# PSUM bank reassignment in the layer-1 attention phase: a deeper score ring, with the small transposes moved into the shared work banks

A Trainium2 kernel in raw Bass, reviewed for correctness before it was run.

## The reference

~~~python
import numpy as np
import jax
import jax.numpy as jnp
def _softmax(x, axis=-1):
    return jax.nn.softmax(x, axis=axis)
def _gelu(x):
    return jax.nn.gelu(x, approximate=True)
def _silu(x):
    return jax.nn.silu(x)
def _sigmoid(x):
    return jax.nn.sigmoid(x)
def _layernorm(x, axis=-1, eps=1e-05):
    m = jnp.mean(x, axis=axis, keepdims=True)
    v = jnp.var(x, axis=axis, keepdims=True)
    return (x - m) / jnp.sqrt(v + eps)
def _scatter_add(tgt, idx, src, axis=0):
    return tgt.at[idx].add(src)
def _segment_sum(src, seg, n):
    return jax.ops.segment_sum(src, seg, n)
kernel_name = 'mk_recurrent_d2_jaxref_r4_da5a5f'
def setup_inputs(seed: int=0):
    np.random.seed(seed)
    _w = jnp.asarray
    def _L0_attn_setup():
        import jax, jax.numpy as jnp
        import numpy as np
        HEADS = 16
        DIM_HEAD = 64
        B, T, C = (4, 512, 256)
        def apply_rope(x):
            d = x.shape[-1]
            seq_len = x.shape[1]
            inv_freq = 1.0 / 10000.0 ** (jnp.arange(0, d, 2, dtype=jnp.float32) / d)
            pos = jnp.arange(seq_len, dtype=jnp.float32)
            ang = pos[:, None] * inv_freq[None, :]
            sin = jnp.sin(ang)[None]
            cos = jnp.cos(ang)[None]
            x1, x2 = (x[..., 0::2], x[..., 1::2])
            rot = jnp.stack([x1 * cos - x2 * sin, x1 * sin + x2 * cos], axis=-1)
            return rot.reshape(x.shape)
        key = jax.random.key(seed)
        ks = jax.random.split(key, 6)
        inner = HEADS * DIM_HEAD
        w = 0.02
        return {'x': jax.random.normal(ks[0], (B, T, C), dtype=jnp.float32), 'Wq': jax.random.normal(ks[1], (C, inner), dtype=jnp.float32) * w, 'Wk': jax.random.normal(ks[2], (C, inner), dtype=jnp.float32) * w, 'Wv': jax.random.normal(ks[3], (C, inner), dtype=jnp.float32) * w, 'Wo': jax.random.normal(ks[4], (inner, C), dtype=jnp.float32) * w, 'bo': jnp.zeros((C,), dtype=jnp.float32)}
    _L0_attn_in = _L0_attn_setup()
    def _L0_ffn_setup():
        import jax, jax.numpy as jnp
        import numpy as np
        DIM = 256
        HIDDEN = 768
        SCALE = 1.0 / 127.0
        def _dequant(w_int, dtype):
            return w_int.astype(dtype) * jnp.asarray(SCALE, dtype)
        key = jax.random.key(seed)
        k_x, k_g, k_u, k_d = jax.random.split(key, 4)
        x = jax.random.normal(k_x, (4, 512, DIM), dtype=jnp.float32)
        w_gate = jax.random.randint(k_g, (HIDDEN, DIM), -127, 128, dtype=jnp.int32)
        w_up = jax.random.randint(k_u, (HIDDEN, DIM), -127, 128, dtype=jnp.int32)
        w_down = jax.random.randint(k_d, (DIM, HIDDEN), -127, 128, dtype=jnp.int32)
        return {'x': x, 'w_gate': w_gate, 'w_up': w_up, 'w_down': w_down}
    _L0_ffn_in = _L0_ffn_setup()
    def _L1_attn_setup():
        import jax, jax.numpy as jnp
        import numpy as np
        EMBED_DIM = 256
        NUM_HEADS = 16
        HEAD_DIM = EMBED_DIM // NUM_HEADS
        key = jax.random.key(seed)
        ks = jax.random.split(key, 9)
        s = 1.0 / np.sqrt(EMBED_DIM)
        mk = lambda k: jax.random.uniform(k, (EMBED_DIM, EMBED_DIM), jnp.float32, -s, s)
        bk = lambda k: jax.random.uniform(k, (EMBED_DIM,), jnp.float32, -s, s)
        return {'input_tensor': jax.random.normal(ks[0], (4, 512, EMBED_DIM), jnp.float32), 'wq': mk(ks[1]), 'bq': bk(ks[2]), 'wk': mk(ks[3]), 'bk_': bk(ks[4]), 'wv': mk(ks[5]), 'bv': bk(ks[6]), 'wo': mk(ks[7]), 'bo': bk(ks[8])}
    _L1_attn_in = _L1_attn_setup()
    def _L1_ffn_setup():
        import jax, jax.numpy as jnp
        import numpy as np
        D_MODEL = 256
        D_FF = 704
        N_EXPERTS = 8
        key = jax.random.key(seed)
        k_in, k1, k2, k3 = jax.random.split(key, 4)
        scale = 0.02
        inputs = jax.random.normal(k_in, (4, N_EXPERTS * 512, D_MODEL), dtype=jnp.float32)
        w1 = jax.random.normal(k1, (N_EXPERTS, D_MODEL, D_FF), dtype=jnp.float32) * scale
        w3 = jax.random.normal(k3, (N_EXPERTS, D_MODEL, D_FF), dtype=jnp.float32) * scale
        w2 = jax.random.normal(k2, (N_EXPERTS, D_FF, D_MODEL), dtype=jnp.float32) * scale
        return {'inputs': inputs, 'w1': w1, 'w3': w3, 'w2': w2}
    _L1_ffn_in = _L1_ffn_setup()
    _d = {'L0_attn_x': _L0_attn_in['x'], 'L0_attn_Wq': _L0_attn_in['Wq'], 'L0_attn_Wk': _L0_attn_in['Wk'], 'L0_attn_Wv': _L0_attn_in['Wv'], 'L0_attn_Wo': _L0_attn_in['Wo'], 'L0_attn_bo': _L0_attn_in['bo'], 'L0_ffn_w_gate': _L0_ffn_in['w_gate'], 'L0_ffn_w_up': _L0_ffn_in['w_up'], 'L0_ffn_w_down': _L0_ffn_in['w_down'], 'L1_attn_wq': _L1_attn_in['wq'], 'L1_attn_bq': _L1_attn_in['bq'], 'L1_attn_wk': _L1_attn_in['wk'], 'L1_attn_bk_': _L1_attn_in['bk_'], 'L1_attn_wv': _L1_attn_in['wv'], 'L1_attn_bv': _L1_attn_in['bv'], 'L1_attn_wo': _L1_attn_in['wo'], 'L1_attn_bo': _L1_attn_in['bo'], 'L1_ffn_w1': _L1_ffn_in['w1'], 'L1_ffn_w3': _L1_ffn_in['w3'], 'L1_ffn_w2': _L1_ffn_in['w2']}
    _x0 = _d['L0_attn_x']
    _d['L0_attn_x'] = jax.random.normal(jax.random.fold_in(jax.random.key(seed), 1), (8, 512, 256), dtype=_x0.dtype)
    del _x0
    return _d
def reference(L0_attn_x, L0_attn_Wq, L0_attn_Wk, L0_attn_Wv, L0_attn_Wo, L0_attn_bo, L0_ffn_w_gate, L0_ffn_w_up, L0_ffn_w_down, L1_attn_wq, L1_attn_bq, L1_attn_wk, L1_attn_bk_, L1_attn_wv, L1_attn_bv, L1_attn_wo, L1_attn_bo, L1_ffn_w1, L1_ffn_w3, L1_ffn_w2):
    def _L0_attn_ref(x, Wq, Wk, Wv, Wo, bo):
        import jax, jax.numpy as jnp
        import numpy as np
        HEADS = 16
        DIM_HEAD = 64
        B, T, C = (4, 512, 256)
        def apply_rope(x):
            d = x.shape[-1]
            seq_len = x.shape[1]
            inv_freq = 1.0 / 10000.0 ** (jnp.arange(0, d, 2, dtype=jnp.float32) / d)
            pos = jnp.arange(seq_len, dtype=jnp.float32)
            ang = pos[:, None] * inv_freq[None, :]
            sin = jnp.sin(ang)[None]
            cos = jnp.cos(ang)[None]
            x1, x2 = (x[..., 0::2], x[..., 1::2])
            rot = jnp.stack([x1 * cos - x2 * sin, x1 * sin + x2 * cos], axis=-1)
            return rot.reshape(x.shape)
        b, t, c = x.shape
        h, d = (HEADS, DIM_HEAD)
        scale = d ** (-0.5)
        def split_heads(z):
            return z.reshape(b, t, h, d).transpose(0, 2, 1, 3).reshape(b * h, t, d)
        q = split_heads(x @ Wq)
        k = split_heads(x @ Wk)
        v = split_heads(x @ Wv)
        q = apply_rope(q)
        k = apply_rope(k)
        sim = jnp.einsum('bid,bjd->bij', q, k) * scale
        causal = jnp.tril(jnp.ones((t, t), dtype=bool))
        sim = jnp.where(causal[None], sim, -jnp.inf)
        attn = jax.nn.softmax(sim, axis=-1)
        out = jnp.einsum('bij,bjd->bid', attn, v)
        out = out.reshape(b, h, t, d).transpose(0, 2, 1, 3).reshape(b, t, h * d)
        return out @ Wo + bo
    def _L0_ffn_ref(x, w_gate, w_up, w_down):
        import jax, jax.numpy as jnp
        import numpy as np
        DIM = 256
        HIDDEN = 768
        SCALE = 1.0 / 127.0
        def _dequant(w_int, dtype):
            return w_int.astype(dtype) * jnp.asarray(SCALE, dtype)
        wg = _dequant(w_gate, x.dtype)
        wu = _dequant(w_up, x.dtype)
        wd = _dequant(w_down, x.dtype)
        gate = jnp.einsum('bsd,hd->bsh', x, wg)
        up = jnp.einsum('bsd,hd->bsh', x, wu)
        h = jax.nn.silu(gate) * up
        return jnp.einsum('bsh,dh->bsd', h, wd)
    def _L1_attn_ref(input_tensor, wq, bq, wk, bk_, wv, bv, wo, bo):
        import jax, jax.numpy as jnp
        import numpy as np
        EMBED_DIM = 256
        NUM_HEADS = 16
        HEAD_DIM = EMBED_DIM // NUM_HEADS
        B, S, E = input_tensor.shape
        H, D = (NUM_HEADS, HEAD_DIM)
        q = input_tensor @ wq.T + bq
        k = input_tensor @ wk.T + bk_
        v = input_tensor @ wv.T + bv
        q = q.reshape(B, S, H, D).transpose(0, 2, 1, 3)
        k = k.reshape(B, S, H, D).transpose(0, 2, 1, 3)
        v = v.reshape(B, S, H, D).transpose(0, 2, 1, 3)
        scores = jnp.einsum('bhsd,bhtd->bhst', q, k) / jnp.sqrt(jnp.float32(D))
        attn = jax.nn.softmax(scores, axis=-1)
        out = jnp.einsum('bhst,bhtd->bhsd', attn, v)
        out = out.transpose(0, 2, 1, 3).reshape(B, S, E)
        return out @ wo.T + bo
    def _L1_ffn_ref(inputs, w1, w3, w2):
        import jax, jax.numpy as jnp
        import numpy as np
        D_MODEL = 256
        D_FF = 704
        N_EXPERTS = 8
        B, T, D = inputs.shape
        E = w1.shape[0]
        C = T // E
        x = inputs.reshape(B, E, C, D)
        gate = jnp.einsum('becd,edf->becf', x, w1)
        up = jnp.einsum('becd,edf->becf', x, w3)
        h = jax.nn.silu(gate) * up
        out = jnp.einsum('becf,efd->becd', h, w2)
        return out.reshape(B, T, D)
    x = L0_attn_x
    xn = _layernorm(x, axis=-1)
    s = _L0_attn_ref(xn, L0_attn_Wq, L0_attn_Wk, L0_attn_Wv, L0_attn_Wo, L0_attn_bo)
    g = _silu(_L0_ffn_ref(xn, L0_ffn_w_gate, L0_ffn_w_up, L0_ffn_w_down))
    x = x + s * g
    xn = _layernorm(x, axis=-1)
    s = _L1_attn_ref(xn, L1_attn_wq, L1_attn_bq, L1_attn_wk, L1_attn_bk_, L1_attn_wv, L1_attn_bv, L1_attn_wo, L1_attn_bo)
    g = _silu(_L1_ffn_ref(xn, L1_ffn_w1, L1_ffn_w3, L1_ffn_w2))
    x = x + s * g
    return x
_drawn_inputs = setup_inputs
def setup_inputs(seed=0):
    import zlib
    import numpy as np
    out = dict(_drawn_inputs(seed))
    spreads = {'L0_attn_bo': (0.0, 0.1)}
    factors = {'L1_attn_wq': 8.0,
     'L1_attn_bq': 8.0,
     'L1_attn_wk': 8.0,
     'L1_attn_wv': 8.0,
     'L1_attn_bv': 8.0,
     'L1_attn_wo': 8.0,
     'L1_attn_bo': 32.319,
     'L1_ffn_w1': 8.0,
     'L1_ffn_w3': 8.0,
     'L1_ffn_w2': 8.0,
     'L1_attn_bk_': 8.0}
    for name, (base, spread) in spreads.items():
        noise = np.random.default_rng([zlib.crc32(name.encode()), seed]).standard_normal(out[name].shape)
        drawn = base * np.exp(spread * noise) if base else spread * noise
        out[name] = jnp.asarray(drawn.astype(out[name].dtype))
    for name, factor in factors.items():
        out[name] = (out[name] * factor).astype(out[name].dtype)
    return out
~~~

## The kernel before

This version passed the check below.

Parts that the change does not touch are left out, as marked.

~~~python
from contextlib import ExitStack
import numpy as np
import concourse.bass as bass
from concourse import mybir
from concourse.alu_op_type import AluOpType as ALU
ACT = mybir.ActivationFunctionType
AXX = mybir.AxisListType.X
F32 = mybir.dt.float32
F32R = mybir.dt.float32r
BF16 = mybir.dt.bfloat16
I32 = mybir.dt.int32
P = 128
B, T, C = 8, 512, 256
NT = T // P
NC = C // P
EPS = 1e-5
H0, D0 = 16, 64
NP0 = H0 // 2
PC0 = 6 * D0
F0 = 768
NF0 = F0 // P
DEQ = 1.0 / 127.0
# ... lines 23 to 30 left out
CE = T // E1
SOFF = [0, 128, 384, 768]
PTOFF = [0, 512, 1024, 896]
NEG = -1.0e30
# ... lines 35 to 41 left out
class Mem:
    def __init__(self, nc, ctx):
        self.nc, self.ctx = nc, ctx
    def sb(self, name, shape, dt=F32):
        return self.ctx.enter_context(self.nc.sbuf_tensor(name, shape, dt))
    def ps(self, name, shape, dt=F32):
        return self.ctx.enter_context(self.nc.psum_tensor(name, shape, dt))
    def sem(self, name):
        return self.ctx.enter_context(self.nc.semaphore(name))
def setup_constants(nc, m, c):
# ... lines 52 to 55 left out
    with nc.Block() as block:
        @block.gpsimd
        def _(pool):
            pool.memset(c.ident[:], 0.0).then_inc(set_done, 1)
            pool.memset(c.identb[:], 0.0).then_inc(set_done, 1)
            pool.memset(c.maskb[:], 0.0).then_inc(set_done, 1)
# ... lines 62 to 68 left out
def load_layer0(nc, m, c, io):
# ... lines 70 to 80 left out
    with ExitStack() as ctx:
# ... lines 82 to 107 left out
        with nc.Block() as block:
# ... lines 109 to 123 left out
            def _(act):
                for i in range(NC):
# ... lines 126 to 128 left out
                    act.mul(o[:, :, 0:2 * D0], v[:, :, 0:2 * D0], 1.0 / 8.0).then_inc(hi_done, 1)
                    act.copy(o[:, :, 2 * D0:], v[:, :, 2 * D0:]).then_inc(hi_done, 1)
                act.wait_ge(wo_in, 16)
                act.copy(c.wo_hi[:], wo_raw[:]).then_inc(hi_done, 1)
                act.wait_ge(wg_in, 16)
                act.copy(flat(c.wg), wg_int[:]).then_inc(int_cast, 1)
                act.wait_ge(wu_in, 16)
                act.copy(flat(c.wu), wu_int[:]).then_inc(int_cast, 1)
                act.wait_ge(aggr_done, B * NT)
                act.wait_ge(eps_set, 1)
                act.activation(dev[:], aggr[:, :, 1], ACT.Sqrt, bias=eps[:]).then_inc(dev_done, 1)
                act.wait_ge(wd_in, 16)
                act.copy(flat(c.wd), wd_int[:]).then_inc(int_cast, 1)
                act.wait_ge(int_cast, 3)
            @block.vector
# ... lines 144 to 168 left out
def layer0(nc, m, c, io):
    with ExitStack() as ctx:
# ... lines 171 to 235 left out
        SLOT = (3, 0, 3, 0)
        FOUR = (3, 0, 1, 2)
        HALF = (slice(0, D0), slice(D0, 2 * D0))
# ... lines 239 to 242 left out
        with nc.Block() as block:
# ... lines 244 to 271 left out
            def _(pe):
# ... lines 273 to 277 left out
                def gate_up(b):
                    for f in range(NF0):
                        for j, wt in enumerate((c.wg, c.wu)):
                            bank = (3 + 2 * f + j) % 4
                            if f < 2:
                                pe.wait_ge(so_done, NT * b + 2 * f + j + 1)
                                if f == 0:
                                    pe.wait_ge(rope_mult, NT * NP0 * b + 3 + j)
# ... lines 286 to 319 left out
                def scores(n, h):
                    pe.wait_ge(k_stacked[h], 32 * n + 32)
                    for i in range(NT):
# ... lines 323 to 329 left out
                        for m in (i - 1, i) if i % 2 else ():
                            bank, at = score(m)
                            pe.matmul(sc[:, bank, at + m * P:at + (m + 1) * P], c.identb[:], c.maskb[:],
                                      start=False, stop=(m > 0)).then_inc(s_done, 1)
                def turn_p(n, h, j):
                    if j == 2 - 2 * h:
# ... lines 336 to 343 left out
                def weigh(n, hp):
# ... lines 345 to 352 left out
                    mm.then_inc(av_done, 1)
                def pair(b, hp, slot="project", turn=True, first=False):
                    n = b * NP0 + hp
                    if first:
# ... lines 357 to 472 left out
            def _(act):
                def exps(n, h, tiles=range(NT)):
                    for i in tiles:
                        act.wait_ge(max_done, 8 * n + 4 * h + (2, 2, 3, 4)[i])
                        bank, at = score(i)
                        act.activation(pr[:, h, SOFF[i]:SOFF[i] + (i + 1) * P], sc[:, bank, at:at + (i + 1) * P], ACT.Exp,
                                       bias=nmax[:, h, i:i + 1], accum_out=rsum[:, h, i:i + 1]).then_inc(exp_done, 1)
                def turn_x(b):
                    for k in range(NC):
                        act.wait_ge(xn_turned, NC * b + k + 1)
                        act.copy(xt_hi[:, k, :], w[:, SLOT[k], :]).then_inc(xt_hi_done, 1)
                def take_v(n, hp, i, bank):
                    act.wait_ge(proj_done, NT * n + i + 1)
                    act.copy(v_ring[:, hp % 4 * NT + i, :], w[:, bank, 4 * D0:PC0]).then_inc(v_done, 1)
                def take_qk(n, h, banks=w):
                    own, other = HALF[h], HALF[1 - h]
                    act.wait_ge(qk_turned, 2 * n + 2)
                    act.copy(qs[own, h, :], banks[own, 1, :]).then_inc(stack_hi, 1)
                    act.wait_ge(qk_turned, 2 * n + 3)
                    act.copy(k1[own, h, :], banks[own, 2, :]).then_inc(stack_hi, 1)
                def take_o(n, hp):
                    act.wait_ge(av_done, n + 2)
                    act.copy(ho_hi[:, bass.ds(hp, 1), :].rearrange("p o t -> p (o t)"), po[:, :]).then_inc(o_hi_done, 1)
                def take_p(n):
                    for turn, (bank, at, width) in enumerate(((3, 1024, 256), (1, 0, 512), (2, 512, 512))):
                        act.wait_ge(p_turned, 6 * n + turn + 1)
                        act.copy(pt[:, 0, at:at + width], w[:, bank, 0:width]).then_inc(pt_a_copied, 1)
                def pair(b, hp, slot="project", turn=True, first=False):
                    n = b * NP0 + hp
                    ahead = (n + 2, hp + 2) if slot == "project" else (n + 1, 0)
# ... lines 503 to 521 left out
                def row(b, last=False):
                    n = b * NP0
                    for f in range(NF0 + 1):
# ... lines 525 to 529 left out
                        if f > 0:
                            act.wait_ge(hid_done, NF0 * b + f)
                            act.copy(ho_hi[:, f - 1, :], hid[:, (f - 1) % 2, :]).then_inc(hid_hi_done, 1)
                    take_qk(n, 0, sc)
                    for i in range(2):
# ... lines 535 to 539 left out
                    for i in range(NT):
                        act.wait_ge(down_done, NT * b + i + 1)
                        act.copy(gate[:, i, :], w[:, FOUR[i], 0:C]).then_inc(g_done, 1)
                    pair(b, 0, first=True)
                    for hp in range(1, NP0 - 2):
# ... lines 545 to 549 left out
                    act.activation(gate[:], gate[:], ACT.Silu, scale=DEQ).then_inc(gate_done, 1)
                act.copy(nmax[:, 0, 0:1], c.ident[:, 0:1]).then_inc(exp_done, 4)
                turn_x(0)
                for i in range(NT):
# ... lines 554 to 557 left out
            def _(dve):
# ... lines 559 to 568 left out
                def maxima(n, h):
                    for i in range(NT):
                        bank, at = score(i)
                        dve.wait_ge(s_done, 8 * n + 4 * h + (2, 2, 3, 4)[i])
                        dve.tensor_reduce(nmax[:, h, i:i + 1], sc[:, bank, at:at + (i + 1) * P], AXX, ALU.max,
                                          negate=True).then_inc(max_done, 1)
                def take_p(n):
                    for j, (at, width) in enumerate(((0, 512), (512, 512), (1024, 256))):
# ... lines 577 to 597 left out
                def take_o(n, hp):
                    dve.wait_ge(o_hi_done, n + 1)
                    at = bass.ds(hp, 1)
                    dve.tensor_tensor(ho_lo[:, at, :].rearrange("p o t -> p (o t)"), po[:, :],
                                      ho_hi[:, at, :].bitcast(F32).rearrange("p o t -> p (o t)"), ALU.subtract).then_inc(o_lo_done, 1)
                def pair(b, hp, slot="project", turn=True, first=False):
                    n = b * NP0 + hp
                    ahead = n + 2 if slot == "project" else n + 1
# ... lines 606 to 628 left out
                def row(b, first=False, last=False):
# ... lines 630 to 659 left out
                    for i in range(NT):
                        dve.wait_ge(wo_done, NT * b + i + 1)
                        if i > 1:
                            dve.wait_ge(mul_done, NT * b + i - 1)
                            dve.wait_ge(x1_ready, NT * b + i - 1)
                        dve.tensor_tensor(so[:, i % 2, :], w[:, FOUR[i], 0:C], c.bo[:], ALU.add).then_inc(so_done, 1)
                norm(0)
                turn_x(0)
# ... lines 668 to 675 left out
            def _(pool):
# ... lines 677 to 699 left out
                def row(b, last=False):
# ... lines 701 to 708 left out
                    for i in range(NT):
                        pool.wait_ge(so_done, NT * b + i + 5)
                        pool.wait_ge(gate_done, b + 1)
                        pool.tensor_tensor(so[:, i % 2, :], so[:, i % 2, :], gate[:, i, :], ALU.mult).then_inc(mul_done, 1)
# ... lines 713 to 738 left out
def rest_z(dve, c, n, s, src):
    dve.wait_ge(c.zt_hi_done, 2 * n + s + 1)
    dve.scalar_tensor_tensor(out=c.zt[:, 1, s, :], in0=src, scalar=c.bz[:, 2 * s + n % 2:2 * s + n % 2 + 1],
                             in1=c.zt[:, 0, s, :].bitcast(F32), op0=ALU.add, op1=ALU.subtract).then_inc(c.zt_lo_done, 1)
def store_z(sp, c, io, n):
    for s, parts in enumerate(((0, 1, 0), (0, 0, 1))):
        sp.wait_ge(c.zt_hi_done, 2 * n + s + 1)
        sp.wait_ge(c.zt_lo_done, 2 * n + s + 1)
        for r, part in enumerate(parts):
            sp.dma_start(io.z1[n % 2, s, :, r], c.zt[:, part, s, :].bitcast(F32)).then_inc(c.z_stored, 16)
def experts(nc, c, io):
    with ExitStack() as ctx:
# ... lines 751 to 759 left out
        SPLIT = 3
# ... lines 761 to 811 left out
        with nc.Block() as block:
# ... lines 813 to 862 left out
            def _(pool):
                pool.memset(c.sel[2 * S3:P], 0.0).then_inc(sel_set, 1)
                pool.wait_ge(sel_set, 1)
                for row in (0, 2):
# ... lines 867 to 876 left out
            def _(act):
                def split(e, u, part):
                    if part == 0:
                        act.wait_ge(down_done, NT * (e - 1))
                    if part < 2:
                        act.wait_ge(w13_in, 48 * e + 48)
                        act.copy((w1h, w3h)[part][u][:], (r1, r3)[part][:]).then_inc(hi13, 1)
                    else:
                        act.wait_ge(w2_in, 48 * e + 48)
                        act.copy(w2h[u][:], r2[:]).then_inc(hi2, 1)
                def split_attention(part):
                    if part == 0:
# ... lines 889 to 891 left out
                    elif part == 1:
                        act.copy(c.w1h0[:, :, C:], r1[:, :, C:]).then_inc(a_hi_done, 1)
                    else:
                        act.copy(c.w2h0[:, 0:NC, :], r2[:, 0:NC, :]).then_inc(a_hi_done, 1)
                def ffn(e, u, last=False):
                    for f in range(NF1 + 1):
# ... lines 898 to 903 left out
                        if f > 0:
                            act.wait_ge(hid_done, NF1 * e + f)
                            part = rows_of(f - 1)
                            act.copy(hh[part, f - 1, :], hid[part, (f - 1) % 2, :]).then_inc(hid_hi_done, 1)
                        if f in (1, 3, 5):
                            if last:
# ... lines 910 to 923 left out
                def turned_hi(b):
                    for k in range(NC):
                        act.wait_ge(xn_turned, NC * b + k + 1)
                        act.copy(c.xt1_hi[:, k, b * T:(b + 1) * T], dn[:, b % 2 * NC + k, :]).then_inc(xt_hi_done, 1)
                act.wait_ge(aggr_done, B * NT)
                act.wait_ge(eps_set, 1)
                act.activation(dev[:], aggr[:, :, 1], ACT.Sqrt, bias=eps[:]).then_inc(dev_done, 1)
                act.wait_ge(rstd_done, 2)
                for b in range(B):
# ... lines 933 to 941 left out
                    if b == SPLIT:
                        act.wait_ge(w13_in, 48)
                        act.copy(w1h[0][:], r1[:]).then_inc(hi13, 1)
                        act.copy(w3h[0][:], r3[:]).then_inc(hi13, 1)
                turned_hi(B - 1)
                act.wait_ge(w2_in, 48)
                act.copy(w2h[0][:], r2[:]).then_inc(hi2, 1)
                for e in range(E1):
                    ffn(e, e % 2, last=e == E1 - 1)
# ... lines 951 to 1024 left out
            def _(pe):
                def tokens(xt, k, e):
                    return xt[:, k, :].rearrange("p (b e k) -> p b e k", b=B, e=E1)[:, :, bass.ds(e, 1), :].rearrange("p b o k -> p b (o k)")
                def ffn(e, u, last=False):
# ... lines 1029 to 1066 left out
                    for i in range(NT):
                        a = hh[:, f, i * P:(i + 1) * P]
                        pe.matmul(dn[:, i, 0:C], a, w2h[u][:, f, :], start=False, stop=False)
                        pe.matmul(dn[:, i, 0:C], a, w2l[u][:, f, :], start=False, stop=True).then_inc(down_done, 1)
                for b in range(B):
                    pe.wait_ge(xn_act, NT // 2 * (b + 1))
# ... lines 1073 to 1083 left out
def attention1(nc, c, io):
    HG = H1 // NG1
    with ExitStack() as ctx:
        t = Mem(nc, ctx)
        wq_hi, wq_lo, wo_hi, wo_lo = c.w1h0, c.w1l0, c.w2h0, c.w2l0
        bv, bo, sel = c.bv1, c.bo1, c.sel
        xs_hi, xs_lo = (t.sb(n, [P, 2, NC, T], F32R) for n in ("xs_hi", "xs_lo"))
        x1 = t.sb("x1_sb", [P, NT, C])
        g1 = t.sb("g1_sb", [P, NT, C])
        vn = t.sb("vn", [P, NT, C])
        qb = t.sb("qb", [P, NG1, 2, T], F32R)
        kb = t.sb("kb", [P, NG1, HG, T], F32R)
        vs = t.sb("vs", [P, NT, H1, 2 * D1])
        pt = t.sb("pt1", [P, 2, HG, NT, T])
        nm = t.sb("nm", [P, 2, NT, HG])
        sn = t.sb("sn", [P, NT, 4, 2 * D1], F32R)
        ou = t.sb("ou", [P, T])
        inv = t.sb("inv", [P, NT, HG, 1])
        on = t.sb("on", [P, NT, C])
        ot_hi, ot_lo = (t.sb(n, [P, NC, T], F32R) for n in ("ot_hi", "ot_lo"))
        so = t.sb("so1", [P, 2, C])
        ps = t.ps("ps", [P, 2, 512])
        pst = t.ps("pst", [P, 2, 512])
        po = t.ps("po1", [P, 512])
        pn = t.ps("pn", [P, 512])
        w = t.ps("w1a", [P, 2, 512])
        sn_hi_done = t.sem("a_sn_hi_done")
        xs_in = [t.sem(f"a_xs_in{r}") for r in range(2)]
        xg_in = t.sem("a_xg_in")
        x_stored = t.sem("a_x_stored")
        x_done = t.sem("a_x_done")
        zs_set = t.sem("a_zs_set")
        sel_copied = t.sem("a_sel_copied")
        vs_set = t.sem("a_vs_set")
        kz_dve = t.sem("a_kz_dve")
        kz_pool = t.sem("a_kz_pool")
        vp_done = t.sem("a_vp_done")
        vn_done = t.sem("a_vn_done")
        stack_in = [t.sem(f"a_stack_in{g}") for g in range(NG1)]
        s_done = t.sem("a_s_done")
        max_done = t.sem("a_max_done")
        sn_done = t.sem("a_sn_done")
        n_turned = t.sem("a_n_turned")
        n_dve = t.sem("a_n_dve")
        n_act = t.sem("a_n_act")
        st_done = t.sem("a_st_done")
        exp_done = t.sem("a_exp_done")
        vs_done = t.sem("a_vs_done")
        av_done = t.sem("a_av_done")
        ou_done = t.sem("a_ou_done")
        o_turned = t.sem("a_o_turned")
        inv_done = t.sem("a_inv_done")
        on_done = t.sem("a_on_done")
        on_turned = t.sem("a_on_turned")
        ot_hi_done = t.sem("a_ot_hi_done")
        ot_lo_done = t.sem("a_ot_lo_done")
        out_done = t.sem("a_out_done")
        so_done = t.sem("a_so_done")
        mul_done = t.sem("a_mul_done")
        Z_PE, Z_ACT, Z_DVE = ((0, 2), (2, 0)), ((0, 3), (2, 1)), ((1, 1), (2, 2))
        V_PE, V_DVE = ((1, 0), (1, 3), (2, 1), (2, 3)), ((1, 1), (2, 0), (2, 2), (3, 0))
        O_PE, O_DVE = ((0, 2), (1, 1), (2, 0), (2, 3)), ((0, 3), (1, 2), (2, 1), (3, 0))
        with nc.Block() as block:
            @block.sync
            def _(sp):
                def load_xs(b):
                    sp.dma_start(xs_hi[:, b % 2].bitcast(F32), io.xt1_hi[:, :, bass.ds(b * T, T)]).then_inc(xs_in[b % 2], 16)
                    sp.dma_start(xs_lo[:, b % 2].bitcast(F32), io.xt1_lo[:, :, bass.ds(b * T, T)]).then_inc(xs_in[b % 2], 16)
                def load_xg(b):
                    for dst, src in ((x1, io.x1), (g1, io.gate1)):
                        sp.dma_start(dst[:], src[bass.ds(b, 1)].rearrange("o (t p) c -> p (o t) c", p=P)).then_inc(xg_in, 16)
                def store(b):
                    sp.wait_ge(x_done, NT * b + NT + 2)
                    sp.dma_start(io.out[bass.ds(b, 1)].rearrange("o (t p) c -> p (o t) c", p=P), x1[:]).then_inc(x_stored, 16)
                    sp.wait_ge(x_stored, 16 * b + 16)
                def load_stacks(q):
                    n, g = q // 2, q % NG1
                    sp.wait_ge(c.z_stored, 96 * n + 96)
                    if q < NG1:
                        sp.wait_ge(kz_pool, g + 1)
                    else:
                        sp.wait_ge(st_done, 16 * (q - NG1) + 16)
                    heads = slice(g % 2 * HG * D1, (g % 2 + 1) * HG * D1)
                    zq, zk = (io.z1[n % 2, s, heads].rearrange("(a e d) r t -> e (d r) a t", e=2, d=D1) for s in range(2))
                    for e in range(2):
                        rows = slice(e * S3, (e + 1) * S3)
                        sp.dma_start(qb[rows, g].bitcast(F32), zq[e]).then_inc(stack_in[g], 16)
                        sp.dma_start(kb[rows, g].rearrange("p (a e) t -> p e a t", e=2)[:, e].bitcast(F32), zk[e]).then_inc(stack_in[g], 16)
                def store_half(b, u):
                    if b > 0:
# ... lines 1174 to 1201 left out
            def _(pool):
                pool.sem_inc(x_done, 2)
                pool.memset(kb[0:2 * S3, 0, HG // 2:HG].bitcast(F32), 0.0).then_inc(kz_pool, 1)
                for g in range(1, NG1):
                    pool.memset(kb[0:2 * S3, g].bitcast(F32), 0.0).then_inc(kz_pool, 1)
                pool.memset(sn[:].bitcast(F32), 0.0).then_inc(zs_set, 1)
                pool.memset(vs[:], 0.0).then_inc(vs_set, 1)
                pool.wait_ge(vs_set, 1)
                pool.memset(vs[:, :, :, D1:D1 + 1], 1.0).then_inc(vs_set, 1)
                def finish(b):
                    for i in range(NT):
                        pool.wait_ge(so_done, NT * b + i + 1)
                        if i == 0:
                            pool.wait_ge(xg_in, 32 * b + 32)
# ... lines 1216 to 1221 left out
            def _(pe):
                def project_half(b, u, s):
                    bank = w[:, s, :]
                    if s == 0:
                        pe.wait_ge(xs_in[b % 2], 32 * (b // 2) + 32)
                    if b == 0:
                        pe.wait_ge(vn_done, NT // 2 + s + 1)
                    elif u == 1 and b == 1:
                        pe.wait_ge(vn_done, NT * b + NT // 2 + s + 1)
                    elif u == 1:
                        pe.wait_ge(ot_lo_done, NC * (b - 2) + s + 1)
                    elif b < 3:
                        pe.wait_ge(c.zt_lo_done, 2 * (2 * b - 1) + s + 1)
                    else:
                        pe.wait_ge(so_done, NT * (b - 3) + NT // 2 + s + 1)
                    project_z(pe, c, 2 * b + u, s, bank, (xs_hi[:, b % 2], xs_lo[:, b % 2]))
                def project_v(b, i):
                    if i > 1:
                        pe.wait_ge(vn_done, NT * b + i - 1)
                    elif b > 0:
                        pe.wait_ge(c.zt_lo_done, 4 * b + i + 1)
                    else:
                        pe.wait_ge(xs_in[0], 32)
                    for k in range(NC):
                        xh, xl = (a[:, b % 2, k, i * P:(i + 1) * P] for a in (xs_hi, xs_lo))
                        pe.matmul(w[:, i % 2, 0:C], xh, wq_hi[:, k, 2 * C:], start=(k == 0), stop=False)
                        pe.matmul(w[:, i % 2, 0:C], xh, wq_lo[:, k, 2 * C:], start=False, stop=False)
                        mm = pe.matmul(w[:, i % 2, 0:C], xl, wq_hi[:, k, 2 * C:], start=False, stop=(k == NC - 1))
                    mm.then_inc(vp_done, 1)
                def score(q, g, h, i):
                    if h == 0 and i == 0:
                        pe.wait_ge(stack_in[g], 64 * (q // NG1) + 64)
                    n = 16 * q + 4 * h + i
                    pe.wait_ge(max_done, n)
                    pe.matmul(ps[:, i % 2, :], qb[0:2 * S3, g, h // 2, i * P:(i + 1) * P], kb[0:2 * S3, g, h, :],
                              start=True, stop=True).then_inc(s_done, 1)
                def score_t(q, g, h, i):
                    if h == 0 and i == 0:
                        pe.wait_ge(n_dve, q + 1)
                        pe.wait_ge(n_act, q + 1)
                    n = 16 * q + 4 * h + i
                    pe.wait_ge(exp_done, n)
                    pe.matmul(pst[:, i % 2, :], kb[:, g, h, i * P:(i + 1) * P], qb[:, g, h // 2, :],
                              start=True, stop=True).then_inc(st_done, 1)
                def weigh(q, g, kt, rows_done):
                    if kt == 0:
                        pe.wait_ge(exp_done, 16 * q + 17)
                        pe.wait_ge(ou_done, q)
                        pe.wait_ge(vs_done, rows_done)
                    for h in range(HG):
                        mm = pe.matmul(po[2 * D1 * h:2 * D1 * (h + 1), :], vs[:, kt, g * HG + h, :], pt[:, g % 2, h, kt, :],
                                       start=(kt == 0), stop=(kt == NT - 1))
                    if kt == NT - 1:
                        mm.then_inc(av_done, 1)
                def turn_n(q):
                    pe.wait_ge(sn_done, q + 1)
                    if not isinstance(q, int) or q > 3:
                        pe.wait_ge(on_done, q - 2)
                    for i in range(NT):
                        mm = pe.transpose(pn[:, i * P:(i + 1) * P], sn[:, i].rearrange("p a b -> p (a b)").bitcast(F32), c.ident[:])
                    mm.then_inc(n_turned, 1)
                def turn_o(q, n_turns):
                    pe.wait_ge(ou_done, q + 1)
                    pe.wait_ge(n_dve, n_turns)
                    pe.wait_ge(n_act, n_turns)
                    for i in range(NT):
                        mm = pe.transpose(pn[:, i * P:(i + 1) * P], ou[:, i * P:(i + 1) * P], c.ident[:])
                    mm.then_inc(o_turned, 1)
                def turn_on(b, k):
                    if k == 0:
                        pe.wait_ge(on_done, NG1 * b + NG1)
                    if b < B - 2:
                        pe.wait_ge(vn_done, NT * (b + 2) + NT // 2 + k + 1)
                    else:
                        pe.wait_ge(so_done, NT * (b - 1) + NT // 2 + k + 1)
                    for i in range(NT):
                        mm = pe.transpose(w[:, k, i * P:(i + 1) * P], on[:, i, k * P:(k + 1) * P], c.ident[:])
                    mm.then_inc(on_turned, 1)
                def out_project(b, i):
                    if i < 2:
                        pe.wait_ge(ot_lo_done, NC * b + NC)
                        if b < B - 2:
                            pe.wait_ge(c.zt_lo_done, 4 * (b + 2) + 2 + i + 1)
                    else:
                        pe.wait_ge(so_done, NT * b + i - 1)
                    for k in range(NC):
                        oh, ol = (a[:, k, i * P:(i + 1) * P] for a in (ot_hi, ot_lo))
                        pe.matmul(w[:, i % 2, 0:C], oh, wo_hi[:, k, :], start=(k == 0), stop=False)
                        pe.matmul(w[:, i % 2, 0:C], oh, wo_lo[:, k, :], start=False, stop=False)
                        mm = pe.matmul(w[:, i % 2, 0:C], ol, wo_hi[:, k, :], start=False, stop=(k == NC - 1))
                    mm.then_inc(out_done, 1)
                def group(b, g, first=False, last=False):
                    q = NG1 * b + g
                    more1, more2 = (not (last and g + n >= NG1) for n in (1, 2))
                    back1, back2 = (not (first and g < n) for n in (1, 2))
                    for h in range(HG):
                        for i in range(NT):
                            if h < HG - 1 and more1:
                                score(q + 1, (g + 1) % NG1, h + 1, i)
                            elif h == HG - 1 and more2:
                                score(q + 2, (g + 2) % NG1, 0, i)
                            score_t(q, g, h, i)
                            if g % 2 == 0 and (h, i) in Z_PE and not last:
                                project_half(b + 1, g // 2, Z_PE.index((h, i)))
                            if g == 1 and (h, i) in V_PE and not last:
                                project_v(b + 1, V_PE.index((h, i)))
                            if g == 3 and (h, i) in O_PE and not first:
                                out_project(b - 1, O_PE.index((h, i)))
                            if h == 1 and i == 2 and back2:
# ... lines 1331 to 1346 left out
                for b in range(B):
                    for g in range(NG1):
                        group(b, g, first=b == 0, last=b == B - 1)
                q = NG1 * B - 1
                for kt in range(NT):
                    weigh(q, NG1 - 1, kt, B)
                for g in (q - 1, q):
                    pe.wait_ge(on_done, g)
                    turn_o(g, q + 1)
                for k in range(NC):
                    turn_on(B - 1, k)
                for i in range(NT):
                    out_project(B - 1, i)
            @block.vector
            def _(dve):
                def maximum(q, g, h, i):
                    if h == 0 and i == 0 and not (isinstance(q, int) and q < 2):
                        dve.wait_ge(sn_done, q - 1)
                    dve.wait_ge(s_done, 16 * q + 4 * h + i + 1)
                    dve.tensor_reduce(nm[:, g % 2, i, h:h + 1], ps[:, i % 2, :], AXX, ALU.max, negate=True).then_inc(max_done, 1)
                def split_n(q, g):
                    dve.wait_ge(max_done, 16 * q + 17)
                    dve.wait_ge(n_turned, q)
                    v = nm[:, g % 2].rearrange("p t (a b) -> p t a b", a=2)
                    dve.tensor_copy(sn[:, :, 0:2, 0:2], v).then_inc(sn_hi_done, 1)
                    dve.wait_ge(sn_hi_done, q + 1)
                    dve.tensor_tensor(sn[:, :, 0:2, 2:4], v, sn[:, :, 0:2, 0:2].bitcast(F32), ALU.subtract).then_inc(sn_done, 1)
                def take_n(q, g):
                    dve.wait_ge(n_turned, q + 1)
                    dve.tensor_copy(qb[2 * S3:P, g, 0, :], pn[0:2 * D1, :]).then_inc(n_dve, 1)
                def take_o(q, g):
                    dve.wait_ge(o_turned, q + 1)
                    v = pn[:].rearrange("p (t h d) -> p t h d", t=NT, h=HG)
                    dve.reciprocal(inv[:], v[:, :, :, D1:D1 + 1]).then_inc(inv_done, 1)
                    dve.wait_ge(inv_done, q + 1)
                    dve.tensor_tensor(on[:, :, g * HG * D1:(g + 1) * HG * D1].rearrange("p t (h d) -> p t h d", h=HG),
                                      v[:, :, :, 0:D1], inv[:].to_broadcast([P, NT, HG, D1]), ALU.mult).then_inc(on_done, 1)
                def take_v(b, i):
                    dve.wait_ge(vp_done, NT * b + i + 1)
                    if b > 0:
                        dve.wait_ge(vs_done, b)
                    dve.tensor_tensor(vn[:, i, :], w[:, i % 2, 0:C], bv[:], ALU.add).then_inc(vn_done, 1)
                def split_ot(b, k):
                    dve.wait_ge(ot_hi_done, NC * b + k + 1)
                    dve.tensor_tensor(ot_lo[:, k, :], w[:, k, :], ot_hi[:, k, :].bitcast(F32), ALU.subtract).then_inc(ot_lo_done, 1)
                def take_out(b, i):
                    dve.wait_ge(out_done, NT * b + i + 1)
                    dve.wait_ge(x_done, NT * b + i + 1)
                    dve.tensor_tensor(so[:, i % 2, :], w[:, i % 2, 0:C], bo[:], ALU.add).then_inc(so_done, 1)
                def group(b, g, first=False, last=False):
                    q = NG1 * b + g
                    more1, more2 = (not (last and g + n >= NG1) for n in (1, 2))
                    back2 = not (first and g < 2)
                    for h in range(HG):
                        if h == HG - 1 and more1:
                            split_n(q + 1, g + 1)
                        for i in range(NT):
# ... lines 1404 to 1418 left out
                            if h == HG - 1 and i == 1 and more1:
                                take_n(q + 1, (g + 1) % NG1)
                dve.memset(kb[0:2 * S3, 0, 0:HG // 2].bitcast(F32), 0.0).then_inc(kz_dve, 1)
                dve.memset(inv[:], 0.0).then_inc(max_done, 1)
                dve.wait_ge(zs_set, 1)
                for h in range(HG):
# ... lines 1425 to 1432 left out
                    maximum(1, 1, 0, i)
                take_n(0, 0)
                for b in range(B):
                    for g in range(NG1):
                        group(b, g, first=b == 0, last=b == B - 1)
                for q in (NG1 * B - 2, NG1 * B - 1):
                    take_o(q, q % NG1)
                for k in range(NC):
                    split_ot(B - 1, k)
                for i in range(NT):
                    take_out(B - 1, i)
            @block.scalar
            def _(act):
                def exps(q, g, h, i):
                    act.wait_ge(st_done, 16 * q + 4 * h + i + 1)
                    act.activation(pt[:, g % 2, h, i, :], pst[:, i % 2, :], ACT.Exp).then_inc(exp_done, 1)
                def take_n(q, g):
                    act.wait_ge(n_turned, q + 1)
                    act.copy(qb[2 * S3:P, g, 1, :], pn[2 * D1:4 * D1, :]).then_inc(n_act, 1)
                def take_o(q):
                    act.wait_ge(av_done, q + 1)
                    act.wait_ge(o_turned, q)
                    act.copy(ou[:], po[:]).then_inc(ou_done, 1)
                def pass_v(b):
                    act.wait_ge(vn_done, NT * b + NT)
                    act.wait_ge(av_done, NG1 * b)
                    act.copy(vs[:, :, :, 0:D1], vn[:].rearrange("p t (h d) -> p t h d", d=D1)).then_inc(vs_done, 1)
                def turn_on(b, k):
                    act.wait_ge(on_turned, NC * b + k + 1)
                    act.copy(ot_hi[:, k, :], w[:, k, :]).then_inc(ot_hi_done, 1)
                def group(b, g, first=False, last=False):
                    q = NG1 * b + g
                    more1 = not (last and g + 1 >= NG1)
                    back2 = not (first and g < 2)
                    for h in range(HG):
                        if h == 0 and g == 1 and not first:
                            pass_v(b)
                        for i in range(NT):
                            exps(q, g, h, i)
                            if h == 0 and i == 0 and back2:
                                take_o(q - 2)
                            if g % 2 == 0 and (h, i) in Z_ACT and not last:
                                s = Z_ACT.index((h, i))
                                round_z(act, c, 2 * (b + 1) + g // 2, s, w[:, s, :])
# ... lines 1477 to 1480 left out
                def pick(g):
                    act.copy(kb[2 * S3:P, g].rearrange("p (a e) t -> p a e t", e=2),
                             sel[2 * S3:P].unsqueeze(1).to_broadcast([P - 2 * S3, 2, 2, T])).then_inc(sel_copied, 1)
                pick(0)
                pick(1)
# ... lines 1486 to 1490 left out
                pick(3)
                act.copy(ou[:, 0:1], c.ident[:, 0:1]).then_inc(exp_done, 1)
                take_n(0, 0)
                for b in range(B):
# ... lines 1495 to 1526 left out
def kernel(**inputs):
# ... lines 1528 to 1554 left out
    aps = {k: nc.dram_tensor(k, v.shape, mybir.dt.from_np(v.dtype), kind="ExternalInput").ap() for k, v in arrays.items()}
    (io.x, io.wqkv0, io.wo0, io.bo0, io.wg0, io.wu0, io.wd0, io.rope, io.wqkv1, io.bz1, io.bv1, io.wo1, io.bo1,
     io.w1, io.w3, io.w2) = aps.values()
    io.x1 = nc.dram_tensor("x1_scratch", (B, T, C), F32, kind="Internal").ap()
    io.gate1 = nc.dram_tensor("gate1_scratch", (B, T, C), F32, kind="Internal").ap()
    io.xt1_hi = nc.dram_tensor("xt1_hi_scratch", (P, NC, B * T), F32, kind="Internal").ap()
    io.xt1_lo = nc.dram_tensor("xt1_lo_scratch", (P, NC, B * T), F32, kind="Internal").ap()
    io.z1 = nc.dram_tensor("z1_scratch", (2, 2, P, 3, T), F32, kind="Internal").ap()
    io.out = nc.dram_tensor("out_dram", (B, T, C), F32, kind="ExternalOutput").ap()
# ... lines 1564 to 1567 left out
~~~

## The change

The score matmuls of layer-1 attention get three PSUM banks instead of two, so TensorE can run one tile further ahead of the row-maximum reductions. The extra bank comes from dropping `pn`. The transposes of the negated maxima (`turn_n`) and of the weighted values (`turn_o`) now land in the two banks of `w`, chosen by `NBANK` and bank 0. New semaphore waits fit these transposes between the projections, the `turn_on` transposes and the output projection that already share `w`.

~~~diff
--- before.py
+++ after.py
@@ -1101,12 +1101,11 @@
         inv = t.sb("inv", [P, NT, HG, 1])
         on = t.sb("on", [P, NT, C])
         ot_hi, ot_lo = (t.sb(n, [P, NC, T], F32R) for n in ("ot_hi", "ot_lo"))
         so = t.sb("so1", [P, 2, C])
-        ps = t.ps("ps", [P, 2, 512])
+        ps = t.ps("ps", [P, 3, 512])
         pst = t.ps("pst", [P, 2, 512])
         po = t.ps("po1", [P, 512])
-        pn = t.ps("pn", [P, 512])
         w = t.ps("w1a", [P, 2, 512])
         sn_hi_done = t.sem("a_sn_hi_done")
         xs_in = [t.sem(f"a_xs_in{r}") for r in range(2)]
         xg_in = t.sem("a_xg_in")
@@ -1139,8 +1138,9 @@
         ot_lo_done = t.sem("a_ot_lo_done")
         out_done = t.sem("a_out_done")
         so_done = t.sem("a_so_done")
         mul_done = t.sem("a_mul_done")
+        NBANK = (0, 0, 1, 0)
         Z_PE, Z_ACT, Z_DVE = ((0, 2), (2, 0)), ((0, 3), (2, 1)), ((1, 1), (2, 2))
         V_PE, V_DVE = ((1, 0), (1, 3), (2, 1), (2, 3)), ((1, 1), (2, 0), (2, 2), (3, 0))
         O_PE, O_DVE = ((0, 2), (1, 1), (2, 0), (2, 3)), ((0, 3), (1, 2), (2, 1), (3, 0))
         with nc.Block() as block:
@@ -1237,8 +1237,10 @@
                     project_z(pe, c, 2 * b + u, s, bank, (xs_hi[:, b % 2], xs_lo[:, b % 2]))
                 def project_v(b, i):
                     if i > 1:
                         pe.wait_ge(vn_done, NT * b + i - 1)
+                        if i == 2 and b > 1:
+                            pe.wait_ge(on_done, NG1 * (b - 1))
                     elif b > 0:
                         pe.wait_ge(c.zt_lo_done, 4 * b + i + 1)
                     else:
                         pe.wait_ge(xs_in[0], 32)
@@ -1251,10 +1253,11 @@
                 def score(q, g, h, i):
                     if h == 0 and i == 0:
                         pe.wait_ge(stack_in[g], 64 * (q // NG1) + 64)
                     n = 16 * q + 4 * h + i
-                    pe.wait_ge(max_done, n)
-                    pe.matmul(ps[:, i % 2, :], qb[0:2 * S3, g, h // 2, i * P:(i + 1) * P], kb[0:2 * S3, g, h, :],
+                    if n > 2:
+                        pe.wait_ge(max_done, n - 1)
+                    pe.matmul(ps[:, n % 3, :], qb[0:2 * S3, g, h // 2, i * P:(i + 1) * P], kb[0:2 * S3, g, h, :],
                               start=True, stop=True).then_inc(s_done, 1)
                 def score_t(q, g, h, i):
                     if h == 0 and i == 0:
                         pe.wait_ge(n_dve, q + 1)
@@ -1273,28 +1276,51 @@
                                        start=(kt == 0), stop=(kt == NT - 1))
                     if kt == NT - 1:
                         mm.then_inc(av_done, 1)
                 def turn_n(q):
+                    b, g = q // NG1, q % NG1
                     pe.wait_ge(sn_done, q + 1)
-                    if not isinstance(q, int) or q > 3:
+                    if q > 3:
                         pe.wait_ge(on_done, q - 2)
-                    for i in range(NT):
-                        mm = pe.transpose(pn[:, i * P:(i + 1) * P], sn[:, i].rearrange("p a b -> p (a b)").bitcast(F32), c.ident[:])
+                    if g == 2 and b < B - 1:
+                        pe.wait_ge(vn_done, NT * (b + 1) + NT)
+                    elif g == 2:
+                        pe.wait_ge(so_done, NT * (b - 2) + NT)
+                    elif q == 0:
+                        pe.wait_ge(c.zt_lo_done, 3)
+                    elif g == 0 and b > 1:
+                        pe.wait_ge(so_done, NT * (b - 2) + 3)
+                    elif g % 2 and b < B - 1:
+                        pe.wait_ge(c.zt_lo_done, 2 * (2 * (b + 1) + g // 2) + 1)
+                    for i in range(NT):
+                        mm = pe.transpose(w[:, NBANK[g], i * P:(i + 1) * P], sn[:, i].rearrange("p a b -> p (a b)").bitcast(F32), c.ident[:])
                     mm.then_inc(n_turned, 1)
                 def turn_o(q, n_turns):
+                    b, g = (q + 2) // NG1, (q + 2) % NG1
                     pe.wait_ge(ou_done, q + 1)
                     pe.wait_ge(n_dve, n_turns)
                     pe.wait_ge(n_act, n_turns)
-                    for i in range(NT):
-                        mm = pe.transpose(pn[:, i * P:(i + 1) * P], ou[:, i * P:(i + 1) * P], c.ident[:])
+                    if b < B - 1 and g % 2 == 0:
+                        pe.wait_ge(c.zt_lo_done, 2 * (2 * (b + 1) + g // 2) + 1)
+                    elif b < B - 1 and g == 1:
+                        pe.wait_ge(vn_done, NT * (b + 1) + 1)
+                    elif b == B:
+                        pe.wait_ge(so_done, NT * (B - 2) + 3)
+                    elif g == 3 and b > 0:
+                        pe.wait_ge(so_done, NT * (b - 1) + 1)
+                    for i in range(NT):
+                        mm = pe.transpose(w[:, 0, i * P:(i + 1) * P], ou[:, i * P:(i + 1) * P], c.ident[:])
                     mm.then_inc(o_turned, 1)
                 def turn_on(b, k):
                     if k == 0:
                         pe.wait_ge(on_done, NG1 * b + NG1)
                     if b < B - 2:
                         pe.wait_ge(vn_done, NT * (b + 2) + NT // 2 + k + 1)
                     else:
                         pe.wait_ge(so_done, NT * (b - 1) + NT // 2 + k + 1)
+                    if k == 1 and b < B - 1:
+                        pe.wait_ge(n_dve, NG1 * b + NG1 + 3)
+                        pe.wait_ge(n_act, NG1 * b + NG1 + 3)
                     for i in range(NT):
                         mm = pe.transpose(w[:, k, i * P:(i + 1) * P], on[:, i, k * P:(k + 1) * P], c.ident[:])
                     mm.then_inc(on_turned, 1)
                 def out_project(b, i):
@@ -1303,8 +1329,10 @@
                         if b < B - 2:
                             pe.wait_ge(c.zt_lo_done, 4 * (b + 2) + 2 + i + 1)
                     else:
                         pe.wait_ge(so_done, NT * b + i - 1)
+                        if i == 2 and b < B - 1:
+                            pe.wait_ge(on_done, NG1 * (b + 1) + 2)
                     for k in range(NC):
                         oh, ol = (a[:, k, i * P:(i + 1) * P] for a in (ot_hi, ot_lo))
                         pe.matmul(w[:, i % 2, 0:C], oh, wo_hi[:, k, :], start=(k == 0), stop=False)
                         pe.matmul(w[:, i % 2, 0:C], oh, wo_lo[:, k, :], start=False, stop=False)
@@ -1361,10 +1389,11 @@
             def _(dve):
                 def maximum(q, g, h, i):
                     if h == 0 and i == 0 and not (isinstance(q, int) and q < 2):
                         dve.wait_ge(sn_done, q - 1)
-                    dve.wait_ge(s_done, 16 * q + 4 * h + i + 1)
-                    dve.tensor_reduce(nm[:, g % 2, i, h:h + 1], ps[:, i % 2, :], AXX, ALU.max, negate=True).then_inc(max_done, 1)
+                    n = 16 * q + 4 * h + i
+                    dve.wait_ge(s_done, n + 1)
+                    dve.tensor_reduce(nm[:, g % 2, i, h:h + 1], ps[:, n % 3, :], AXX, ALU.max, negate=True).then_inc(max_done, 1)
                 def split_n(q, g):
                     dve.wait_ge(max_done, 16 * q + 17)
                     dve.wait_ge(n_turned, q)
                     v = nm[:, g % 2].rearrange("p t (a b) -> p t a b", a=2)
@@ -1372,12 +1401,12 @@
                     dve.wait_ge(sn_hi_done, q + 1)
                     dve.tensor_tensor(sn[:, :, 0:2, 2:4], v, sn[:, :, 0:2, 0:2].bitcast(F32), ALU.subtract).then_inc(sn_done, 1)
                 def take_n(q, g):
                     dve.wait_ge(n_turned, q + 1)
-                    dve.tensor_copy(qb[2 * S3:P, g, 0, :], pn[0:2 * D1, :]).then_inc(n_dve, 1)
+                    dve.tensor_copy(qb[2 * S3:P, g, 0, :], w[0:2 * D1, NBANK[g], :]).then_inc(n_dve, 1)
                 def take_o(q, g):
                     dve.wait_ge(o_turned, q + 1)
-                    v = pn[:].rearrange("p (t h d) -> p t h d", t=NT, h=HG)
+                    v = w[:, 0, :].rearrange("p (t h d) -> p t h d", t=NT, h=HG)
                     dve.reciprocal(inv[:], v[:, :, :, D1:D1 + 1]).then_inc(inv_done, 1)
                     dve.wait_ge(inv_done, q + 1)
                     dve.tensor_tensor(on[:, :, g * HG * D1:(g + 1) * HG * D1].rearrange("p t (h d) -> p t h d", h=HG),
                                       v[:, :, :, 0:D1], inv[:].to_broadcast([P, NT, HG, D1]), ALU.mult).then_inc(on_done, 1)
@@ -1447,9 +1476,9 @@
                     act.wait_ge(st_done, 16 * q + 4 * h + i + 1)
                     act.activation(pt[:, g % 2, h, i, :], pst[:, i % 2, :], ACT.Exp).then_inc(exp_done, 1)
                 def take_n(q, g):
                     act.wait_ge(n_turned, q + 1)
-                    act.copy(qb[2 * S3:P, g, 1, :], pn[2 * D1:4 * D1, :]).then_inc(n_act, 1)
+                    act.copy(qb[2 * S3:P, g, 1, :], w[2 * D1:4 * D1, NBANK[g], :]).then_inc(n_act, 1)
                 def take_o(q):
                     act.wait_ge(av_done, q + 1)
                     act.wait_ge(o_turned, q)
                     act.copy(ou[:], po[:]).then_inc(ou_done, 1)
~~~

## The check

The check is the build for the chip, then a run in the instruction-level simulator with its race detector on. The run must end, and the outputs must be finite and agree with the reference within bounds. The ways it can end:

A. it passes
B. a data race: two accesses to the same memory (SBUF, PSUM or DRAM) that nothing orders, a PSUM bank conflict among them
C. a semaphore race: a wait that different increments can meet, or an increment or clear that is not ordered with a wait and can change what the wait sees
D. deadlock or hang: instructions wait on each other for ever, whether the build finds the cycle, the simulator stops, or the run times out
E. NaN or inf turns up in an output or on the way
F. wrong values: finite, but they differ from the reference by more than the check allows
G. a read of memory that was never written or still holds another tile's data, or an access out of bounds
H. the build refuses the kernel: no space, an operand or instruction that the hardware rules do not allow, or a check of the builder such as low-precision accumulation
I. the chip stops the program with an error

## The review, before the run

**Capacity.** Before: 2+2+1+1+2 = 8 banks. After: `ps` 3, `pst` 2, `po` 1, `w` 2 = 8. It fits.

**Score ring.** `max_done` starts at 1 from the `inv` memset. Score n reuses the bank of n-3, so it needs maxima 0..n-3, a count of n-2, plus 1. `pe.wait_ge(max_done, n - 1)` is exact. Scores 0 to 2 use fresh banks. Both sides compute the same `n % 3`, and scores are issued contiguously across groups.

**Bank 0 of `w`, within one batch b.** TensorE order is by slot (h,i), taking `turn_o` at (1,2) and `turn_n` early in h=3.
- g=0: `project_half` at (0,2) follows `turn_n(4b)`, whose readers are covered by the `n_dve`/`n_act` waits of `score_t` at (0,0). `turn_o` waits `zt_lo_done` 4(b+1)+1, exactly half s=0. `turn_n(4b+1)` waits `on_done` 4b-1.
- g=1: `project_v` 0, then `turn_o` waiting `vn_done` 4(b+1)+1. `project_v` 2 then waits `on_done` 4b, which is `take_o(4b-1)`. `turn_on` k=0 waits both `vn_done` and `on_done`.
- g=2: `project_half` waits `ot_lo_done`, `turn_o` waits `zt_lo_done` 4(b+1)+3, and `turn_n(4b+3)` waits `on_done` 4b+1.
- g=3: `out_project` 0, then `turn_o` waiting `so_done` 4(b-1)+1. `out_project` 2 waits `on_done` 4b+2. `turn_n(4b+4)` waits `so_done` 4(b-1)+3.

**Bank 1.** `turn_n` for g=2 waits `vn_done` 4(b+1)+4, after `project_v` 3. `turn_on` k=1 then waits `n_dve` and `n_act` 4b+3. Later uses keep their old waits.

**Edges.**
- q=0 waits `zt_lo_done` 3, which is half n=1, s=0.
- q=3 has no `on_done` wait, although `turn_o(0)` used bank 0. `sn_done` 4 comes from a later VectorE instruction than `take_o(0)`. The old `pn` code relied on the same order.
- b=7, g=0 and g=1: bank 0 last held a `turn_n`, covered by the `n_turns` waits.
- b=7, g=2: `turn_o(28)` follows `turn_on(6,0)` with no `ot_lo_done` wait, because no `project_half` lies between. In earlier batches `project_half` at (0,2) needs `split_ot` k=0, so VectorE must run it by slot (0,2). The score at (1,2) is n=506 and waits `max_done` 505, which includes VectorE's maximum of slot (0,3). The read is therefore ordered, indirectly.
- b=7, g=1: `turn_n(30)` waits `so_done` 24, the last bank 1 user.
- Tail: `turn_o(30)` waits `so_done` 27. `turn_o(31)` waits `on_done` 31. `turn_on(7,0)` waits 32.

**Deadlock.** The new TensorE waits must point at VectorE work reachable without later scores.
- `take_v` 0 and `rest_z` 0 run at (1,1), and `take_out` 0 at (0,3), all before `turn_o`.
- `take_v` 3 is at (3,0), and its score is issued before `turn_n` in that slot.
- `out_project` 2 at (2,0) needs `take_o` by VectorE slot (2,0). That call is not shown. One slot after `turn_o` gives (1,3), matching the lag of the `V_PE`/`V_DVE` and `O_PE`/`O_DVE` pairs and free for every g. A slot of (2,1) or later would hang.
- `turn_on` k=1 must come after `turn_n` on TensorE, and `take_n` must precede the `turn_on` copy on ScalarE.

**Bank collisions.** The Trainium skill's PSUM page describes collisions per bank and 32-partition quadrant. `take_n` reads partitions 0:32 on VectorE and 32:64 on ScalarE, as before.

**Contents.** Four transposes fill all 512 columns before `take_n` or `take_o` reads them. Projections restart with `start=True` and read only what they wrote. The arithmetic is unchanged.

**Semaphores.** Each semaphore named in a new wait is incremented by one engine only.

Least trusted: the indirect ordering of `turn_o(28)` after `split_ot(6,0)`, and the unseen slots of `take_o` and `turn_on`.

A 78%, B 8%, C 1%, D 8%, E 1%, F 2%, G 1%, H 1%, I 0%.

Forecast: A.

## The result

The version passed the check. It also gave the right result on a Trainium2 chip.

## An earlier try

An earlier version of this change deadlocked:

~~~text
DeadlockException: Deadlock detected!
simulate(): machine quiescent with 55 timeline(s) still parked — deadlock:
  core 0 I-20939: parked on SemWait { wait: SyncWait { sync_type: semaphore, id: 224, ant_name: Some("a_st_done"), wait_mode: sem_ge_imm, wait_value: Some(64), wait_reg: None }, receive_overhead_ns: 0 }
  core 0 I-21291: parked on SemWait { wait: SyncWait { sync_type: semaphore, id: 236, ant_name: Some("a_so_done"), wait_mode: sem_ge_imm, wait_value: Some(1), wait_reg: None }, receive_overhead_ns: 8 }
  core 0 I-21924: parked on DeviceAcquire { device: Engine { engine: PE, component: WAIT_STAGE }, role: OTHER, parts: DeviceParts { mask: 65535, mode: 0 } }
  core 0 I-21924: parked on SemWait { wait: SyncWait { sync_type: semaphore, id: 161, ant_name: Some("zt_lo_done"), wait_mode: sem_ge_imm, wait_value: Some(9), wait_reg: None }, receive_overhead_ns: 29 }
  core 0 I-21925: parked on DeviceAcquire { device: Engine { engine: PE, component: WAIT_STAGE }, role: OTHER, parts: DeviceParts { mask: 65535, mode: 0 } }
  core 0 I-21926: parked on DeviceAcquire { device: Engine { engine: PE, component: WAIT_STAGE }, role: OTHER, parts: DeviceParts { mask: 65535, mode: 0 } }
[cut]
~~~

From that version to this one:

~~~diff
--- before.py
+++ after.py
@@ -1279,22 +1279,24 @@
                 def turn_n(q):
                     b, g = q // NG1, q % NG1
                     pe.wait_ge(sn_done, q + 1)
                     if q > 3:
                         pe.wait_ge(on_done, q - 2)
                     if g == 2 and b < B - 1:
                         pe.wait_ge(vn_done, NT * (b + 1) + NT)
                     elif g == 2:
                         pe.wait_ge(so_done, NT * (b - 2) + NT)
+                    elif q == 0:
+                        pe.wait_ge(c.zt_lo_done, 3)
                     elif g == 0 and b > 1:
                         pe.wait_ge(so_done, NT * (b - 2) + 3)
-                    elif b < B - 1:
-                        pe.wait_ge(c.zt_lo_done, 2 * (2 * (b + 1) + g // 2) + 1 if q > 0 else 3)
+                    elif g % 2 and b < B - 1:
+                        pe.wait_ge(c.zt_lo_done, 2 * (2 * (b + 1) + g // 2) + 1)
                     for i in range(NT):
                         mm = pe.transpose(w[:, NBANK[g], i * P:(i + 1) * P], sn[:, i].rearrange("p a b -> p (a b)").bitcast(F32), c.ident[:])
                     mm.then_inc(n_turned, 1)
                 def turn_o(q, n_turns):
                     b, g = (q + 2) // NG1, (q + 2) % NG1
                     pe.wait_ge(ou_done, q + 1)
                     pe.wait_ge(n_dve, n_turns)
                     pe.wait_ge(n_act, n_turns)
                     if b < B - 1 and g % 2 == 0:
~~~

## Which parts matter

Each of these was run through the same check:

- the change without its part at lines 1307 to 1366 (from `for k in range(NC):`) of the kernel before: failed with a data race ("PsumBankConflict: PSUM bank conflict (core 0): PE WRITE(ps) and the earlier DVE READ(ps) both use PSUM bank 0, partitions 0-31, and nothing orders them: the earlier instruction is DVE instruction #2102 and engine PE is only synchronized with DVE instructions through #2100. Two engines may not access one 2048-byte PSUM bank within the same 32-partition quadrant at the same time, reads included and whether or not their bytes overlap (here partitions 0-127 on DVE and 0-127 on PE): the bank is one single-ported RAM per partition and the hardware does not arb")

## Why

**Score ring.** `max_done` starts at 1, from `dve.memset(inv[:], 0.0).then_inc(max_done, 1)`. Score n overwrites the bank of score n-3. It therefore needs maxima 0 to n-3, which are n-2 increments, plus the seed: `pe.wait_ge(max_done, n - 1)`. A wait one lower would let the matmul write a bank that VectorE may still be reading (not run).

**Writer and reader must use the same index.** The run without lines 1307 to 1366 dropped two things: the `ps[:, n % 3, :]` index in `maximum`, and the `on_done` wait in `out_project`. It failed on `ps`, so the index explains the failure.
- VectorE then read `ps[:, i % 2, :]` while TensorE wrote `n % 3`.
- Score 3 writes bank 0 after `max_done` 2, which covers only maximum 0. Maximum 2 also reads bank 0, and nothing orders the two.
- The message says the same: a `PE WRITE(ps)` against a `DVE READ(ps)` in bank 0, two VectorE instructions past the last one TensorE had waited for.

**`turn_n(4)`, batch 1, g=0.** The earlier try had `elif b < B - 1` with the wait `2 * (2 * (b + 1) + g // 2) + 1 if q > 0 else 3`. For b=1, g=0 that is `zt_lo_done` 9.
- Code order on TensorE: `turn_n(4)` must come before `score_t` of q=4 at (0,0). That call waits for `n_dve` 5, and `take_n(4)` gives it only after `n_turned` 5.
- The ninth increment comes from half n=4, s=0, which is `project_half(2, 0, 0)`. `Z_PE` places it at (0,2) of group (1,0), after that `score_t`.
- So the waiter stands before the holder on one in-order engine, and the wait can never be met.
- The log agrees. A PE instruction is parked on `zt_lo_done` 9, and another instruction on `a_st_done` 64, so the 64 `score_t` of q=0 to 3 were not all done.

The new branches change the behaviour for q=4 alone. Every other (b, g) gets the same wait as before.

**Why q=4 needs no such wait.** `turn_n(4)` still waits for `on_done` q-2 = 2, which is the end of `take_o(1)`. `turn_o(1)` is the last earlier writer of bank 0. Group (0,3) issues no `out_project`, since `first` is true there, and no `project_half`, since g is odd.

**Odd g.** For b below B - 1, `turn_n(4b+1)` waits for `zt_lo_done` 4(b+1)+1, and `turn_n(4b+3)` for 4(b+1)+3. These are the s=0 halves issued at (0,2) of groups g=0 and g=2. The review places `turn_n` for the next group in h=3, after that slot, so the producer comes first.

**Other shared uses of `w`.** `out_project` with i=2 waits for `on_done` `NG1 * (b + 1) + 2`, which is `take_o` of the `turn_o` just written to bank 0. `turn_on` with k=1 waits for both `n_dve` and `n_act`, because `take_n` is split between VectorE and ScalarE. Both waits apply for b below B - 1, and each orders the overwrite after the transpose is read. Whether another wait already gives that order depends on slots in omitted lines (neither was left out alone).

**What the evidence does not settle.** No run removes one of the new `w` waits alone, so the pass does not show that each is needed. The `out_project` wait was out only together with the index change. The slots of `take_o` and `turn_on` are in omitted lines. For them the pass decides, not a count. No timing is shown, so whether the third score bank gains speed is open.

## On a chip

This version did give the right result on a Trainium2 chip, so values and completion are supported there by that run. By the Trainium skill's page on PSUM, the hardware neither arbitrates nor stalls a bank collision, and near the edge of the overlap it can return wrong data without an error. The ordering therefore rests on the simulator's race detector and the semaphore counts, not on one good chip run.

## The review in hindsight

The forecast was right. Two steps decided it: the exact count for the three-bank ring ("`pe.wait_ge(max_done, n - 1)` is exact", with "Both sides compute the same `n % 3`"), and the walk through both `w` banks in TensorE order. The run with the index left out confirms the second half of the first step.

There is a real gap. The review wrote "`turn_n(4b+4)` waits `so_done` 4(b-1)+3" as if it held for every b. At b=0 that is q=4, the `so_done` branch needs `b > 1`, and no branch after `on_done` applies. The edge list covers q=0, q=3 and several of batch 7, but not q=4, where the earlier try hung. `on_done` 2 closes it, and one line would have said so.

The deadlock section also asked mainly whether VectorE work could be reached without later scores. It did not set the `zt_lo_done` waits of `turn_n` beside TensorE's own `project_half`, which is the check that finds the earlier fault.

## What to carry to other kernels

When a PSUM bank is handed to a new user, list its users in the issuing engine's order and, for each new wait, check that the instruction behind the awaited increment is issued earlier on that engine. Evaluate a wait formula with several branches at the first and last trip and at each trip where the branch taken changes: the earlier try hung at one (b, g) pair, in the second batch, where the general formula named work still to come. When a ring changes its depth, change the index in the writer and the reader together and recount the wait with any seed increment; leaving the reader at `i % 2` was a PSUM bank conflict at once.
